# A change to a kernel

A Trainium2 kernel in raw Bass for eight cores. Each change is traced through the code before it is run; then its result is given, and at the end why.

## The inputs

From the reference program:

~~~python
kernel_name = 'mk_early_fusion_d1_tok_img2048_r4_c209aa'
~~~

The reference program's inputs, by name, type and shape, before any split over the cores:

~~~text
x: float32 [8, 192, 64, 2]
txt: float32 [8, 128, 512]
L0_tok_log_dt: float32 [192]
L0_tok_B_ri: float32 [192, 64, 2]
L0_tok_inv_A_real: float32 [192, 64]
L0_tok_A_imag: float32 [192, 64]
L0_attn_Wq: float32 [512, 512]
L0_attn_Wk: float32 [512, 128]
L0_attn_Wv: float32 [512, 128]
L0_attn_Wo: float32 [512, 512]
L0_ffn_w1: float32 [2048, 512]
L0_ffn_b1: float32 [2048]
L0_ffn_w2: float32 [512, 2048]
L0_ffn_b2: float32 [512]
~~~

## The kernel

This version passes the check below. Parts that the changes do not touch are left out, as marked.

~~~python
from contextlib import ExitStack
import numpy as np
import concourse.bass as bass
from concourse import mybir
from concourse.alu_op_type import AluOpType as ALU
ACT = mybir.ActivationFunctionType
AX = mybir.AxisListType
F32 = mybir.dt.float32
BF16 = mybir.dt.bfloat16
I32 = mybir.dt.int32
CORES = 8
P = 128
TOK, TXT, D = 192, 128, 512
SEQ = TOK + TXT
TILES = ((0, P), (P, P), (2 * P, SEQ - 2 * P))
NT = len(TILES)
NS = 64
HEADS, KV, DK = 32, 8, 16
GQ = HEADS // KV
PAIRS = DK // 2
INNER = 2048
KC = D // P
IC = INNER // P
STEP = 32
BLOCKS = D // STEP
HALF = STEP // 2
TAB = TOK // 2
GROUPS, PART = TOK // 64, 16
PARTS = 64 // PART
ROUND = 12582912.0
INV2PI = float(np.float32(1.0 / (2.0 * np.pi)))
TWO_PI = float(np.nextafter(np.float32(2.0 * np.pi), np.float32(0)))
PI_A = 6.28125
PI_B = float(np.float32(int((2.0 * np.pi - PI_A) * 2 ** 22) / 2 ** 22))
PI_C = float(np.float32(2.0 * np.pi - PI_A - PI_B))
LOG2E = float(np.float32(1.0 / np.log(2.0)))
LN2_A = 0.693359375
LN2_B = float(np.float32(np.log(2.0) - LN2_A))
NEG = -1.0e30
TINY = 1.0e-37
def spread(ap, axis, n):
    ap = ap.unsqueeze(axis)
    shape = list(ap.shape)
    shape[axis] = n
    return ap.to_broadcast(shape)
class Chain:
    def __init__(self, engine, sem):
        self.engine, self.sem, self.k = engine, sem, 0
    def link(self, ins):
        self.k += 1
        ins.then_inc(self.sem, 1)
    def wait(self, step=None):
        self.engine.wait_ge(self.sem, self.k if step is None else step)
def make_consts():
# ... lines 55 to 58 left out
    rope = np.stack([cos, sin, sin, cos], axis=1)
    ident = np.eye(P, dtype=np.float32)
    i = np.arange(P)
    hidden = lambda row, col: np.where(col > row, np.float32(NEG), np.float32(0))
    above = hidden(i[:, None], i[None, :])
# ... lines 64 to 79 stand in the diff
            L0_ffn_w1, L0_ffn_b1, L0_ffn_w2, L0_ffn_b2):
    arr = lambda a: np.asarray(a, dtype=np.float32)
    by_parts = lambda a: arr(a).reshape(GROUPS, PARTS, PART, -1).transpose(1, 0, 2, 3).reshape(arr(a).shape)
    modes = lambda a: by_parts(a).reshape(2, TAB, NS).transpose(0, 2, 1).reshape(P, TAB)
    log_dt = np.repeat(by_parts(L0_tok_log_dt).reshape(2, 1, TAB), NS, axis=1).reshape(P, TAB)
# ... lines 85 to 87 left out
    blocks = lambda w, n: np.ascontiguousarray(arr(w).reshape(n, P, -1).transpose(1, 0, 2))
    by_groups = lambda w: arr(w).reshape(KC, 2, GQ, DK, D).transpose(0, 2, 1, 3, 4).reshape(D, D)
    rope, consts = make_consts()
    same = {
        "rope": rope, "consts": consts, "wq": split(L0_attn_Wq), "wk": split(L0_attn_Wk),
        "wv": blocks(L0_attn_Wv, KC), "wo": blocks(by_groups(L0_attn_Wo), KC),
# ... lines 94 to 249 stand in the diff
                for dst, src in tokens_out(b):
                    nc.scalar.copy(dst, src).then_inc(s_kx, 1)
        @block.vector
# ... lines 253 to 262 stand in the diff
                ch.wait()
                ch.link(nc.vector.bn_aggr(mv[:, t, :], stats[:, t, :]))
            dve.wait_ge(s_raw, 16)
            ts("WHOLE", LD, LOG2E, 126.0, ALU.mult, ALU.min)
# ... lines 267 to 489 stand in the diff
                    nc.vector.tensor_copy(dst, src).then_inc(s_kx, 1)
            dve.wait_ge(s_kx, BANKS * GROUPS)
# ... lines 492 to 511 stand in the diff
            for _ in range(CLOCK):
                nc.tensor.matmul(psK[0].rearrange("p r c -> p (r c)"), consts[:, 0:P], consts[:, 0:PART * BLOCKS], start=True, stop=True)
class Heads:
    ROWS = 3 * DK
    def __init__(self, nc, sb, sem, k_rows, q_rows):
# ... lines 517 to 519 left out
        self.s_fill = sem("s_heads_filled")
        self.s_in = [sem(f"s_heads_in{u}") for u in range(3)]
        self.s_stored = [sem(f"s_parts_stored{u}") for u in range(3)]
        self.rows = (KV * PAIRS, P, P)
        self.scratch = [k_rows, q_rows[0:HEADS // 2], q_rows[HEADS // 2:HEADS]]
    def fill(self, pool):
        fills = ((self.k[32:64, :, :], 1.0), (self.k[64:P, :, :].bitcast(F32), 0.0),
                 (self.q[32:64, :, :].bitcast(F32), 0.0), (self.q[64:P, :, :].bitcast(F32), 0.0))
        for n, (rows, value) in enumerate(fills):
            self.nc.gpsimd.memset(rows, value).then_inc(self.s_fill, 1)
# ... lines 530 to 535 left out
    def store_part(self, engine, u, part):
        rows = self.scratch[u][:, part * DK:(part + 1) * DK, :].rearrange("h (c e) t -> h c (e t)", e=2)
        engine.dma_start(rows, self.parts[0:self.rows[u], u, part].rearrange("p e t -> p (e t)")).then_inc(self.s_stored[u], 16)
    def load(self, engine, u):
        engine.wait_ge(self.s_stored[u], 32)
        dst = self.k if u == 0 else self.q[:, (u - 1) * 16:u * 16]
        rows = self.scratch[u].rearrange("h c t -> c h t")
        both, high = (dst[DK:3 * DK], dst[0:DK]) if u == 0 else (dst[0:2 * DK], dst[2 * DK:3 * DK])
        engine.dma_start(both, rows).then_inc(self.s_in[u], 16)
        engine.dma_start(high, rows[0:DK]).then_inc(self.s_in[u], 16)
def project(nc, env, heads, X, signs):
    with ExitStack() as ctx:
        sb = lambda n, s, d=F32: ctx.enter_context(nc.sbuf_tensor(n, s, d))
        sem = lambda n: ctx.enter_context(nc.semaphore(n))
        consts, rope = env["consts"], env["rope"]
        ident = consts[:, 0:P]
        Z, zT = sb("ln1_z", [P, NT, D]), sb("ln1_zt", [P, KC, SEQ])
        stats, mv = env["ln_stats"], env["ln_mv"]
        var, power, rstd = sb("ln1_var", [P, NT]), sb("ln1_power", [P, 2, NT]), sb("ln1_rstd", [P, NT])
# ... lines 555 to 557 left out
        psE = [ctx.enter_context(nc.psum_tensor(f"psE{i}", [P, 2, 512], F32)) for i in range(2)]
        psV = ctx.enter_context(nc.psum_tensor("psV", [P, NT, KV, DK], F32))
        s_ln, s_var, s_rstd, s_z, s_zt, s_zout = (sem(n) for n in ("s_ln1", "s_ln1_var", "s_ln1_rstd", "s_z", "s_z_turned", "s_z_out"))
        s_power, s_qk, s_v = (sem(n) for n in ("s_ln1_power", "s_qk", "s_v"))
# ... lines 562 to 676 left out
                    mm = nc.tensor.matmul(psV[p0:p0 + r, min(t, 2)].rearrange("p g d -> p (g d)"), zT[:, k, t0:t0 + r], env["wv"][:, k, :],
                                          start=(k == 0), stop=(k == KC - 1))
            mm.then_inc(s_v, 1)
def project_heads(nc, env, k, done=None, tiles=range(NT)):
# ... lines 681 to 686 left out
def attention(nc, env, heads, X, signs):
    with ExitStack() as ctx:
        sb = lambda n, s, d=F32: ctx.enter_context(nc.sbuf_tensor(n, s, d))
        sem = lambda n: ctx.enter_context(nc.semaphore(n))
        consts, maskb, identb = env["consts"], env["maskb"], env["identb"]
# ... lines 692 to 694 left out
        R, RM = heads.ROWS, heads.ROWS + 2
# ... lines 696 to 708 left out
        s_mrow, s_kk, s_exp, s_part = [sem(f"s_max_rows{i}") for i in range(KV)], sem("s_scores"), sem("s_exp"), sem("s_max_high")
# ... lines 710 to 724 left out
                    tiles.append(("last", g // 2))
# ... lines 726 to 979 left out
        self.w1, self.w2 = sb("w1_signs", [P, KC, INNER], BF16), sb("w2_signs", [P, IC, D], BF16)
        half = self.CHUNKS // 2
        self.stage, self.sizes = sb("w_stage", [P, self.RING, self.CHUNK]), sb("w_sizes", [P, 2, half])
        self.s_load = [sem(f"s_w_loaded{i}") for i in range(self.RING)]
        self.s_sign, self.s_size = sem("s_w_signs"), sem("s_w_sizes")
        flat = lambda w: w.rearrange("p k n -> p (k n)")
# ... lines 986 to 995 left out
    def size(self, act, i):
        act.wait_ge(self.s_sign, i + 1)
        w, half = self.stage[:, i % self.RING, :], self.CHUNKS // 2
        self.nc.scalar.activation(w, w, ACT.Abs, accum_out=self.sizes[:, i // half, i % half:i % half + 1]).then_inc(self.s_size, 1)
# ... lines 1000 to 1008 left out
def feed_forward(nc, env, signs, X, out):
    QUARTERS = (4, 4, 2)
    FIRST = [sum(QUARTERS[:n]) for n in range(NT + 1)]
    TURNED_0, TURNED_INS = 16, ((0, 1), (1, 0))
    LARGEST_LAST = (0, 0)
    BY_POOL = 1
# ... lines 1015 to 1023 left out
    with ExitStack() as ctx:
        sb = lambda n, s, d=F32: ctx.enter_context(nc.sbuf_tensor(n, s, d))
        sem = lambda n: ctx.enter_context(nc.semaphore(n))
        ident, b1, b2, mv, numbers = env["consts"][:, 0:P], env["b1"], env["b2"], env["ln_mv"], env["numbers"]
# ... lines 1028 to 1049 left out
        turns = [("in", n, 0) for n in range(NT)] + [("inner", n, q) for n in range(NT) for q in range(QUARTERS[n])]
# ... lines 1051 to 1183 left out
            def link(ins):
                ch.link(ins)
                ch.wait()
# ... lines 1187 to 1278 left out
        def _(pe):
# ... lines 1280 to 1317 left out
            def second_layer(n, q):
# ... lines 1319 to 1324 left out
                for c in range(KC * q, KC * q + KC):
                    if n < NT - 1:
                        mm = nc.tensor.matmul(psY[n][:, :], gq[:, n, c, :], signs.w2[:, c, :], start=(c == 0), stop=(c == last))
                    else:
                        for half in range(2):
                            for part in range(2):
                                rows, w = slice(part * HALF_ROWS, (part + 1) * HALF_ROWS), signs.w2[:, half * IC // 2 + c, part * D // 2:(part + 1) * D // 2]
                                mm = nc.tensor.matmul(psY[n][rows, 0:D // 2], gq[:, n, c, half * HALF_ROWS:(half + 1) * HALF_ROWS], w,
                                                      start=(c == 0 and half == 0), stop=(c == last and half == 1))
                if q == QUARTERS[n] - 1:
                    mm.then_inc(s_f2, 1)
# ... lines 1336 to 1347 left out
                    if n == 1 and q == 0:
                        weights_mean(1)
                    if (n, q) in TURN_IN:
                        turn_in(TURN_IN.index((n, q)) + 1)
            for u, part in enumerate(INNER_PARTS):
# ... lines 1353 to 1359 stand in the diff
        X = sb("X", [P, NT, D])
        consts, rope = sb("consts", [P, CONSTS]), sb("rope", [P, 4, SEQ])
        env = {"consts": consts, "rope": rope, "identb": sb("identb", [P, P], BF16), "maskb": sb("maskb", [P, MASKS - P], BF16)}
        for name, w in (("wq", wq), ("wk", wk), ("wv", wv), ("wo", wo)):
            env[name] = sb("sb_" + name, list(w.shape))
        for name in ("s_consts", "s_txt", "s_attn_w", "s_rope"):
            env[name] = sem(name)
        env["ln_stats"], env["ln_mv"] = sb("ln_stats", [P, NT, 6]), sb("ln_mv", [P, NT, 2])
        env["numbers"] = Numbers(nc, sb, sem)
        def loads_early(sp):
            sp.dma_start(consts[:, :], consts_in).then_inc(env["s_consts"], 16)
        def loads_late(sp):
            sp.dma_start(X[TOK - P:P, 1, :], txt[0:2 * P - TOK, :]).then_inc(env["s_txt"], 16)
            for p0 in (0, P // 2):
                sp.dma_start(X[p0:p0 + SEQ - 2 * P, 2, :], txt[2 * P - TOK:TXT, :]).then_inc(env["s_txt"], 16)
            sp.dma_start(rope[:, :, :], rope_in).then_inc(env["s_rope"], 16)
            for name, w in (("wk", wk), ("wq", wq), ("wv", wv), ("wo", wo)):
                dst = env[name]
# ... lines 1378 to 1384 stand in the diff
        env["banks"] = [ctx.enter_context(nc.psum_tensor(f"psP{i}", [P, 512], F32)) for i in range(NT)]
        env["s_bias"], env["s_wo"] = sem("s_bias"), sem("s_projected")
        env["bias_in"] = (b1, b2)
        with ExitStack() as of_heads:
            heads.more(lambda n, s, d=F32: of_heads.enter_context(nc.sbuf_tensor(n, s, d)))
# ... lines 1390 to 1396 stand in the diff
    maps = lay_out(**inputs)
    nc = _bacc.Bacc("TRN2", target_bir_lowering=False, num_devices=CORES)
    args = [nc.dram_tensor("in_" + n, maps[0][n].shape, F32, kind="ExternalInput").ap() for n in _NAMES]
    args.append(nc.dram_tensor("out", (SEQ, D), F32, kind="ExternalOutput").ap())
# ... lines 1401 to 1404 left out
~~~

## The check

Each version is built for the chip and then run in the instruction-level simulator with its race detector on. The run must end, and the outputs must be finite and agree with the reference within bounds. A version can fail by a data race, a semaphore race, a deadlock, NaN or inf, wrong values, a read of memory that it has not written, or a refusal by the build. The simulator fills memory that was never written with NaN and refuses most reads of bytes that still belong to an earlier tile.

## Change 1, to the kernel above

~~~diff
--- before.py
+++ after.py
@@ -64,16 +64,14 @@
     above64 = hidden(i[:, None] % 64, i[None, :64])
     below = above.T
     below64 = hidden(i[None, :64], i[:, None] % 64)
-    re = (i < NS)
-    lanes = np.stack([np.where(re, 0.25, 0.0), np.where(re, -0.25, 0.0), np.where(re, 1.0, -1.0)], axis=1).astype(np.float32)
     order = np.zeros((P, P), np.float32)
     order[i, i - i % STEP + np.where(i % STEP < HALF, HALF + i % STEP, STEP - 1 - i % STEP)] = 1.0
     lower = (i % (2 * DK) < DK)
     halves = np.stack([lower, ~lower], axis=1).astype(np.float32)
-    masks = np.concatenate([ident, above, above64, below, below64, lanes, order, halves], axis=1)
+    masks = np.concatenate([ident, above, above64, below, below64, order, halves], axis=1)
     return np.ascontiguousarray(rope.astype(np.float32)), np.ascontiguousarray(masks.astype(np.float32))
 MASKS = P + 2 * (P + 64)
-LANES, ORDER = MASKS, MASKS + 3
+ORDER = MASKS
 HALVES = ORDER + P
 CONSTS = HALVES + 2
 def lay_out(x, txt, L0_tok_log_dt, L0_tok_B_ri, L0_tok_inv_A_real, L0_tok_A_imag, L0_attn_Wq, L0_attn_Wk, L0_attn_Wv, L0_attn_Wo,
@@ -94,156 +92,111 @@
         "w1": blocks(arr(L0_ffn_w1).T, KC), "w2": blocks(arr(L0_ffn_w2).T, IC),
         "b1": np.ascontiguousarray(arr(L0_ffn_b1)), "b2": np.ascontiguousarray(arr(L0_ffn_b2)),
     }
-    on_lanes = lambda a: np.tile(a, (2, 1))
-    same["lanes"] = np.ascontiguousarray(np.stack([on_lanes(by_parts(L0_tok_inv_A_real).T), np.tile(by_parts(L0_tok_log_dt), (P, 1))], axis=1))
     maps = []
     for core in range(CORES):
         own = {"ssm": np.ascontiguousarray(np.stack(shared + parts(arr(x)[core]), axis=1)), "txt": np.ascontiguousarray(arr(txt)[core])}
         maps.append({**same, **own})
     return maps
-def state_space(nc, env, ssm_in, lanes_in, X, heads):
+MAGNITUDE = 0x7FFFFFFF
+def state_space(nc, env, ssm_in, X, heads):
     with ExitStack() as ctx:
         sb = lambda n, s, d=F32: ctx.enter_context(nc.sbuf_tensor(n, s, d))
         sem = lambda n: ctx.enter_context(nc.semaphore(n))
         consts = env["consts"]
         raw = sb("ssm_raw", [P, 7, TAB])
-        LD, IA, AI, BR, BI, CR, CI = (raw[:, j, :] for j in range(7))
-        names = ("dt", "RA", "AR", "WP", "K1", "T0", "MR", "MI", "CBR", "CBI", "D2", "RD", "E1", "TH", "S1", "SH", "SH2",
-                 "C1", "EM", "RE", "IM", "QR", "QI", "QA", "QB", "MX", "MN", "T", "CA", "RC", "AT", "SW", "W0", "W1", "W2", "W3", "W4", "W5",
-                 "A0", "A1", "A2", "U16", "K16", "POLY", "REST", "WHOLE", "SIGN", "NEGR")
-        small = sb("ssm_small", [P, len(names), TAB])
-        S = {n: small[:, j, :] for j, n in enumerate(names)}
+        LD, AI, BR, BI, C = raw[:, 0, :], raw[:, 2, :], raw[:, 3, :], raw[:, 4, :], raw[:, 5:7, :]
+        single = ("WHOLE", "REST", "POLY", "dt", "WP", "K1", "T0", "ARA", "AR", "E1", "TH", "EM", "RA2", "AI2", "D2", "RD",
+                  "K16", "U16", "R16", "K32", "R32", "X17", "R17", "PHI", "SH")
+        pairs = ("EX", "PM", "PX", "CB", "NM", "NX", "M", "G", "TRI", "RR", "FF", "AA", "EMX", "SHX", "TS", "PQ", "QX", "Q")
+        small, wide = sb("ssm_small", [P, len(single), TAB]), sb("ssm_pairs", [P, len(pairs), 2, TAB])
+        S = {n: small[:, j, :] for j, n in enumerate(single)} | {n: wide[:, j] for j, n in enumerate(pairs)}
+        RA = S["EX"][:, 1, :]
         power = sb("ssm_power", [P, TAB], I32)
-        quarter = sb("ssm_quarter", [P, 1])
-        turns, blocks, second = sb("ssm_turns", [P, TAB]), sb("ssm_block_turns", [P, TAB]), sb("ssm_second", [P, 2, TAB])
-        both, coef = sb("ssm_both", [P, 2, TOK]), sb("ssm_coef", [P, 2, TOK])
-        lanes, rate = sb("ssm_lanes", [P, 2, TOK]), sb("ssm_rate", [P, 3, TOK])
-        NV, FIRST = HALF + 1, HALF // 2 + 1
-        CHV = (slice(0, FIRST), slice(FIRST, NV))
-        phv, phw = sb("ssm_phv", [P, NV, TOK]), sb("ssm_phw", [P, BLOCKS, TOK])
-        rounded = sb("ssm_rounded", [P, 2, FIRST * TOK])
-        rounded_v = [rounded[:, j, 0:(c.stop - c.start) * TOK].rearrange("p (k h) -> p k h", h=TOK) for j, c in enumerate(CHV)]
-        rounded_w = rounded[:, :, 0:BLOCKS * GROUPS * PART].rearrange("p s (c h) -> p s c h", c=BLOCKS)
-        magv, magw = sb("ssm_magv", [P, STEP, TOK]), sb("ssm_magw", [P, BLOCKS, TOK])
-        V, W = sb("ssm_v", [P, STEP, TOK]), sb("ssm_w", [P, BLOCKS, TOK])
+        turned = sb("ssm_turned", [P, 4, TAB])
+        quarters = sb("ssm_quarters", [P, 2])
+        turns, blocks = sb("ssm_turns", [P, TAB]), sb("ssm_block_turns", [P, TAB])
+        NV, NW = HALF + 1, BLOCKS // 2 + 1
+        CHV = (slice(0, HALF // 2 + 1), slice(HALF // 2 + 1, NV))
+        fv, fw = sb("ssm_fv", [P, 2, NV, TAB]), sb("ssm_fw", [P, 3, NW, TAB])
+        rv, rw = sb("ssm_rv", [P, NV, TAB]), sb("ssm_rw", [P, NW, TAB])
+        magv, magw = sb("ssm_magv", [P, STEP, TAB]), sb("ssm_magw", [P, BLOCKS, TAB])
+        V, W = sb("ssm_v", [P, 2, STEP, TAB]), sb("ssm_w", [P, 2, BLOCKS, TAB])
+        A, B = sb("ssm_a", [P, 2, NW, TAB]), sb("ssm_b", [P, 2, NW, TAB])
         KT = sb("ssm_kt", [GROUPS * STEP, 64, BLOCKS])
         psK = [ctx.enter_context(nc.psum_tensor(f"psK{i}", [P, PART, BLOCKS], F32)) for i in range(PARTS)]
         BANKS, of_bank = 4, BLOCKS // 4
         psX = [ctx.enter_context(nc.psum_tensor(f"psXK{i}", [P, of_bank, GROUPS, STEP], F32)) for i in range(BANKS)]
-        q_v, q_w, flip = (consts[:, LANES + j:LANES + j + 1] for j in range(3))
-        s_raw, s_lanes, s_coefs = sem("s_ssm_rates_in"), sem("s_ssm_lanes_in"), sem("s_ssm_coefs_in")
-        s_dve, s_decay, s_rate2, s_turns, s_blocks = sem("s_ssm_dve"), sem("s_decay"), sem("s_lane_rate"), sem("s_turns"), sem("s_block_turns")
-        s_arate, s_exp, s_sine, s_spread, s_bspread, s_at = (
-            sem(n) for n in ("s_log_decay", "s_small_exp", "s_small_sine", "s_turns_spread", "s_block_turns_spread", "s_arctan"))
-        s_ratio, s_coef, s_cspread, s_quarter = sem("s_ratio"), sem("s_coef_ready"), sem("s_coef_spread"), sem("s_quarter")
-        s_phv, s_phvp, s_blockph, s_magp, s_rnv, s_wrv, s_sinv, s_mag = (sem(n) for n in ("s_phv", "s_phv_pool", "s_block_phases", "s_magnitudes_pool", "s_rnv", "s_wrapped_v", "s_sin_v", "s_magnitudes"))
-        s_magw, s_phw, s_rnw, s_wrw, s_sinw, s_v, s_vp, s_w = (sem(n) for n in ("s_mag_w", "s_phw", "s_rnw", "s_wrapped_w", "s_sin_w", "s_v_ready", "s_v_ready_pool", "s_w_ready"))
+        s_raw, s_coefs, s_quarter, s_dve = sem("s_ssm_rates_in"), sem("s_ssm_coefs_in"), sem("s_quarter"), sem("s_ssm_dve")
+        s_ex, s_rate, s_arate, s_exp, s_turns, s_blocks = (sem(n) for n in ("s_decay", "s_rate", "s_log_decay", "s_small_exp", "s_turns", "s_block_turns"))
+        s_magv, s_magw, s_xv, s_rv, s_wv, s_av, s_sv = (sem(n) for n in ("s_mag_v", "s_mag_w", "s_steps_v", "s_rounded_v", "s_wrapped_v", "s_abs_v", "s_sines_v"))
+        s_xw, s_rw, s_ww, s_aw, s_sw = (sem(n) for n in ("s_steps_w", "s_rounded_w", "s_wrapped_w", "s_abs_w", "s_sines_w"))
+        s_coefph, s_coefsin, s_v, s_w = sem("s_coef_phase"), sem("s_coef_sines"), sem("s_v_ready"), sem("s_w_ready")
         s_kmm, s_kact, s_kdve, s_kturn, s_kx = (sem(n) for n in ("s_k_ready", "s_k_copied_act", "s_k_copied_dve", "s_k_turned", "s_k_rows"))
-        part = [slice(i * GROUPS * PART, (i + 1) * GROUPS * PART) for i in range(PARTS)]
-        BY_DVE, BY_POOL = (0, 1, 2, 3, 4, 9, 10, 11, 12), (5, 6, 7, 8, 13, 14, 15, 16)
-        LATER_STEPS, FROM_ACT = range(1, HALF), HALF + 1 + BLOCKS // 2 + 1
+        HALF_GROUPS = TAB // PART
+        W_UNITS = ((0, 3), (3, 5), (5, 6))
+        K_ORDER = (0, 2, 1, 3)
         CLOCK = 2
         block = ctx.enter_context(nc.Block())
-        def both_lanes(sp, dst, src, done):
-            for ri in range(2):
-                for t in range(2):
-                    sp.dma_start(dst[ri * NS:(ri + 1) * NS, ..., t * TAB:(t + 1) * TAB], src[t * NS:(t + 1) * NS]).then_inc(done, 16)
-        def side_of_v(j, mirrored):
-            side = slice(j * HALF // 2 + mirrored, (j + 1) * HALF // 2 + mirrored)
-            e = slice(j * HALF // 2 + mirrored * HALF, (j + 1) * HALF // 2 + mirrored * HALF)
-            return V[:, e, :], phv[:, side, :], magv[:, e, :]
         def tokens_out(b):
             cols = slice(b * of_bank * STEP, (b + 1) * of_bank * STEP)
             return [(X[p0:p0 + 64, t, cols].rearrange("p (c a) -> p c a", a=STEP), psX[b][0:64, :, j, :]) for j, (p0, t) in enumerate(((0, 0), (64, 0), (0, 1)))]
         @block.sync
         def _(sp):
             sp.dma_start(raw[:, 0:3, :], ssm_in[:, 0:3, :]).then_inc(s_raw, 16)
-            sp.dma_start(lanes[:, :, :], lanes_in).then_inc(s_lanes, 16)
             sp.dma_start(raw[:, 3:7, :], ssm_in[:, 3:7, :]).then_inc(s_coefs, 16)
             env["loads_early"](sp)
-            sp.wait_ge(s_turns, 1)
-            both_lanes(sp, both[:, 0, :], turns, s_spread)
-            sp.wait_ge(s_blocks, 1)
-            both_lanes(sp, both[:, 1, :], blocks, s_bspread)
-            sp.wait_ge(s_coef, 1)
-            both_lanes(sp, coef, second, s_cspread)
             env["loads_late"](sp)
         @block.gpsimd
         def _(pool):
-            tt, ts = nc.gpsimd.tensor_tensor, nc.gpsimd.tensor_scalar
-            nc.gpsimd.memset(quarter[:, :], TWO_PI / 4).then_inc(s_quarter, 1)
-            for e in LATER_STEPS:
-                pool.wait_ge(s_mag, 2 + e)
-                tt(magv[:, e, :], magv[:, 2 * HALF - 1 - e, :], magv[:, 0, :], ALU.mult).then_inc(s_magp, 1)
-            pool.wait_ge(env["s_consts"], 16)
-            pool.wait_ge(s_spread, 64)
-            for k in BY_POOL:
-                ts(phv[:, k, :], both[:, 0, :], float(k), q_v, ALU.mult, ALU.add).then_inc(s_phvp, 1)
-            pool.wait_ge(s_bspread, 64)
-            for c in range(BLOCKS):
-                ts(phw[:, c, :], both[:, 1, :], float(c), q_w, ALU.mult, ALU.add).then_inc(s_blockph, 1)
-            pool.wait_ge(s_mag, FROM_ACT)
-            for c in range(BLOCKS // 2 + 1, BLOCKS):
-                tt(magw[:, c, :], magw[:, c - BLOCKS // 2, :], magw[:, BLOCKS // 2, :], ALU.mult).then_inc(s_magp, 1)
-            pool.wait_ge(s_magp, len(LATER_STEPS) + BLOCKS // 2 - 1)
-            pool.wait_ge(s_cspread, 64)
-            for i, x in enumerate(part):
-                tt(magw[:, :, x], magw[:, :, x], spread(coef[:, 1, x], 1, BLOCKS), ALU.mult).then_inc(s_magw, 1)
-                if i == 0:
-                    pool.wait_ge(s_sinv, 2)
-                    to, sines, sizes = side_of_v(1, False)
-                    tt(to, sines, sizes, ALU.mult).then_inc(s_vp, 1)
-            pool.wait_ge(s_magw, PARTS)
+            nc.gpsimd.memset(quarters[:, 0:1], TWO_PI / 4).then_inc(s_quarter, 1)
+            nc.gpsimd.memset(quarters[:, 1:2], -TWO_PI / 4).then_inc(s_quarter, 1)
+            pool.wait_ge(s_quarter, 2)
             heads.fill(pool)
             env["numbers"].fill(pool)
         @block.scalar
         def _(act):
+            go = nc.scalar.activation
+            plus, minus = quarters[:, 0:1], quarters[:, 1:2]
             act.wait_ge(s_raw, 16)
-            nc.scalar.activation(S["RA"], IA, ACT.Exp).then_inc(s_decay, 1)
-            act.wait_ge(s_lanes, 16)
-            nc.scalar.activation(rate[:, 0:2, :], lanes[:, :, :], ACT.Exp).then_inc(s_decay, 1)
-            act.wait_ge(s_rate2, 1)
-            for e in [0] + list(range(STEP - 1, HALF - 1, -1)):
+            go(S["EX"], raw[:, 0:2, :], ACT.Exp).then_inc(s_ex, 1)
+            act.wait_ge(s_rate, 1)
+            for e in range(STEP):
                 a = HALF + e if e < HALF else STEP - 1 - e
-                nc.scalar.activation(magv[:, e, :], rate[:, 2, :], ACT.Exp, scale=float(a)).then_inc(s_mag, 1)
+                go(magv[:, e, :], S["ARA"], ACT.Exp, scale=float(a)).then_inc(s_magv, 1)
+            act.wait_ge(s_turns, 1)
+            for j, c in enumerate(CHV):
+                for k in range(c.start, c.stop):
+                    go(fv[:, 1, k, :], turns[:, :], ACT.Copy, scale=float(k)).then_inc(s_xv, 1)
+                act.wait_ge(s_xv, c.stop)
+                go(rv[:, c, :], fv[:, 1, c, :], ACT.Copy, bias=ROUND).then_inc(s_rv, 1)
             act.wait_ge(s_arate, 1)
-            nc.scalar.activation(S["E1"], S["AR"], ACT.Exp).then_inc(s_exp, 1)
-            nc.scalar.activation(S["TH"], S["AR"], ACT.Tanh, scale=0.5).then_inc(s_exp, 1)
-            for c in range(BLOCKS // 2 + 1):
-                nc.scalar.activation(magw[:, c, :], rate[:, 2, :], ACT.Exp, scale=float(STEP * c)).then_inc(s_mag, 1)
-            act.wait_ge(s_turns, 1)
-            nc.scalar.activation(S["SH"], turns[:, :], ACT.Sin, scale=TWO_PI / 2).then_inc(s_sine, 1)
-            nc.scalar.activation(S["S1"], turns[:, :], ACT.Sin, scale=TWO_PI).then_inc(s_sine, 1)
-            def rounding_v(j):
-                c = CHV[j]
-                act.wait_ge(s_phv, sum(k < c.stop for k in BY_DVE))
-                act.wait_ge(s_phvp, sum(k < c.stop for k in BY_POOL))
-                nc.scalar.activation(rounded_v[j], phv[:, c, :], ACT.Copy, bias=ROUND).then_inc(s_rnv, 1)
-            rounding_v(0)
-            act.wait_ge(s_ratio, 1)
-            nc.scalar.activation(S["AT"], S["T"], ACT.Arctan).then_inc(s_at, 1)
-            act.wait_ge(s_quarter, 1)
-            act.wait_ge(s_at, 1)
-            nc.scalar.activation(S["CA"], S["AT"], ACT.Sin, scale=-1.0, bias=quarter[:, :]).then_inc(s_at, 1)
-            rounding_v(1)
-            for j, c in enumerate(CHV):
-                act.wait_ge(s_wrv, j + 1)
-                nc.scalar.activation(phv[:, c, :], phv[:, c, :], ACT.Sin, scale=-TWO_PI).then_inc(s_sinv, 1)
-            def rounding(i):
-                act.wait_ge(s_phw, i + 1)
-                nc.scalar.activation(rounded_w[:, i % 2], phw[:, :, part[i]], ACT.Copy, bias=ROUND).then_inc(s_rnw, 1)
-            def sines(i):
-                act.wait_ge(s_wrw, i + 1)
-                nc.scalar.activation(phw[:, :, part[i]], phw[:, :, part[i]], ACT.Sin, scale=-TWO_PI).then_inc(s_sinw, 1)
-            rounding(0)
-            rounding(1)
-            sines(0)
-            sines(1)
-            for i in range(2, PARTS):
-                rounding(i)
-                sines(i)
-            for i in (0, 2):
-                act.wait_ge(s_kmm, i + 1)
+            go(S["E1"], S["AR"], ACT.Exp).then_inc(s_exp, 1)
+            go(S["TH"], S["AR"], ACT.Tanh, scale=0.5).then_inc(s_exp, 1)
+            act.wait_ge(s_blocks, 1)
+            for k in range(NW):
+                go(fw[:, 1, k, :], blocks[:, :], ACT.Copy, scale=float(k)).then_inc(s_xw, 1)
+            act.wait_ge(s_xw, NW)
+            go(rw[:, :, :], fw[:, 1], ACT.Copy, bias=ROUND).then_inc(s_rw, 1)
+            act.wait_ge(s_quarter, 2)
+            act.wait_ge(s_coefph, 2)
+            go(S["SH"], turns[:, :], ACT.Sin, scale=TWO_PI / 2).then_inc(s_coefsin, 1)
+            go(turned[:, 1, :], S["FF"][:, 0, :], ACT.Sin, scale=TWO_PI).then_inc(s_coefsin, 1)
+            go(turned[:, 2, :], S["FF"][:, 1, :], ACT.Sin, scale=-TWO_PI).then_inc(s_coefsin, 1)
+            go(turned[:, 0::3, :], S["AA"], ACT.Sin, scale=-TWO_PI, bias=plus).then_inc(s_coefsin, 1)
+            act.wait_ge(s_av, 2)
+            go(fv[:, 0], fv[:, 0], ACT.Sin, scale=-TWO_PI, bias=plus).then_inc(s_sv, 1)
+            go(fv[:, 1], fv[:, 1], ACT.Sin, scale=-TWO_PI).then_inc(s_sv, 1)
+            act.wait_ge(s_aw, 1)
+            go(fw[:, 2], fw[:, 0], ACT.Sin, scale=TWO_PI, bias=minus).then_inc(s_sw, 1)
+            go(fw[:, 1], fw[:, 1], ACT.Sin, scale=-TWO_PI).then_inc(s_sw, 1)
+            act.wait_ge(s_sw, 1)
+            go(fw[:, 0], fw[:, 0], ACT.Sin, scale=-TWO_PI, bias=plus).then_inc(s_sw, 1)
+            for e in range(BLOCKS):
+                c = BLOCKS // 2 + e if e < BLOCKS // 2 else BLOCKS - 1 - e
+                go(magw[:, e, :], S["ARA"], ACT.Exp, scale=float(STEP * c)).then_inc(s_magw, 1)
+            for n in (0, 1, 2):
+                i = K_ORDER[n]
+                act.wait_ge(s_kmm, n + 1)
                 nc.scalar.copy(KT[:, i * PART:(i + 1) * PART, :], psK[i][0:GROUPS * STEP]).then_inc(s_kact, 1)
             for b in (0, 1):
                 act.wait_ge(s_kturn, b + 1)
@@ -253,10 +206,16 @@
         def _(dve):
             ch = Chain(dve, s_dve)
             g = lambda x: S[x] if isinstance(x, str) else x
-            tt = lambda o, a, b, op: ch.link(nc.vector.tensor_tensor(g(o), g(a), g(b), op))
-            ts = lambda o, a, s1, s2, op0, op1=None: ch.link(
-                nc.vector.tensor_scalar(g(o), g(a), s1, s2, op0) if op1 is None else nc.vector.tensor_scalar(g(o), g(a), s1, s2, op0, op1))
-            stt = lambda o, a, s, b, op0, op1: ch.link(nc.vector.scalar_tensor_tensor(out=g(o), in0=g(a), scalar=s, in1=g(b), op0=op0, op1=op1))
+            def tt(o, a, b, op):
+                ch.link(nc.vector.tensor_tensor(g(o), g(a), g(b), op))
+                return ch.k
+            def ts(o, a, s1, s2, op0, op1=None):
+                ch.link(nc.vector.tensor_scalar(g(o), g(a), s1, s2, op0) if op1 is None else nc.vector.tensor_scalar(g(o), g(a), s1, s2, op0, op1))
+                return ch.k
+            def stt(o, a, s, b, op0, op1):
+                ch.link(nc.vector.scalar_tensor_tensor(out=g(o), in0=g(a), scalar=s, in1=g(b), op0=op0, op1=op1))
+                return ch.k
+            two = lambda x: spread(g(x), 1, 2)
             stats, mv = env["ln_stats"], env["ln_mv"]
             def statistics(t):
                 ch.link(nc.vector.bn_stats(stats[:, t, :], X[:, t, :]))
@@ -267,223 +226,152 @@
             ch.wait()
             ts("WHOLE", "WHOLE", -126.0, ROUND, ALU.max, ALU.add)
             ch.wait()
-            ts("WHOLE", "WHOLE", ROUND, None, ALU.subtract)
-            ch.wait()
-            stt("REST", "WHOLE", -LN2_A, LD, ALU.mult, ALU.add)
+            last = ts("WHOLE", "WHOLE", ROUND, None, ALU.subtract)
+            dve.wait_ge(s_ex, 1)
+            nc.vector.scalar_tensor_tensor(out=S["ARA"], in0=S["EX"][:, 0, :], scalar=-1.0, in1=RA, op0=ALU.mult, op1=ALU.mult).then_inc(s_rate, 1)
+            ch.wait(last)
+            last = stt("REST", "WHOLE", -LN2_A, LD, ALU.mult, ALU.add)
             ts(power[:, :], "WHOLE", 127.0, None, ALU.add)
-            ch.wait()
-            stt("REST", "WHOLE", -LN2_B, "REST", ALU.mult, ALU.add)
+            ch.wait(last)
+            last = stt("REST", "WHOLE", -LN2_B, "REST", ALU.mult, ALU.add)
+            ch.wait(last)
+            last = ts("POLY", "REST", 1.0 / 5040.0, None, ALU.mult)
             ts(power[:, :], power[:, :], 23, None, ALU.logical_shift_left)
-            ch.wait()
-            ts("POLY", "REST", 1.0 / 5040.0, None, ALU.mult)
-            dve.wait_ge(s_decay, 2)
-            nc.vector.scalar_tensor_tensor(out=rate[:, 2, :], in0=rate[:, 0, :], scalar=-1.0, in1=rate[:, 1, :], op0=ALU.mult, op1=ALU.mult).then_inc(s_rate2, 1)
             dve.wait_ge(s_coefs, 16)
-            ch.wait()
-            stt("POLY", "POLY", 1 / 720.0, "REST", ALU.add, ALU.mult)
-            last = ch.k
-            tt("W0", CR, BR, ALU.mult)
-            ch.wait(last)
-            stt("POLY", "POLY", 1 / 120.0, "REST", ALU.add, ALU.mult)
-            last = ch.k
-            tt("W1", CI, BI, ALU.mult)
-            ch.wait(last)
-            stt("POLY", "POLY", 1 / 24.0, "REST", ALU.add, ALU.mult)
-            last = ch.k
-            tt("W2", CR, BI, ALU.mult)
-            ch.wait(last)
-            stt("POLY", "POLY", 1 / 6.0, "REST", ALU.add, ALU.mult)
-            last = ch.k
-            tt("W3", CI, BR, ALU.mult)
-            ch.wait(last)
-            stt("POLY", "POLY", 0.5, "REST", ALU.add, ALU.mult)
-            last = ch.k
-            tt("CBR", "W0", "W1", ALU.subtract)
-            ch.wait(last)
-            stt("POLY", "POLY", 1.0, "REST", ALU.add, ALU.mult)
-            last = ch.k
-            tt("CBI", "W2", "W3", ALU.add)
-            ch.wait(last)
-            stt("dt", "POLY", 1.0, power[:, :].bitcast(F32), ALU.add, ALU.mult)
-            last = ch.k
-            tt("W4", "RA", "RA", ALU.mult)
-            ch.wait(last)
-            tt("WP", AI, "dt", ALU.mult)
-            last = ch.k
-            nc.vector.scalar_tensor_tensor(out=S["AR"], in0=S["RA"], scalar=-1.0, in1=S["dt"], op0=ALU.mult, op1=ALU.mult).then_inc(s_arate, 1)
-            ch.wait(last)
-            ts("K1", "WP", INV2PI, ROUND, ALU.mult, ALU.add)
-            last = ch.k
-            tt("W5", AI, AI, ALU.mult)
-            ch.wait(last)
-            ts("K1", "K1", ROUND, None, ALU.subtract)
-            last = ch.k
-            tt("A0", "CBR", "RA", ALU.mult)
-            ch.wait(last)
-            stt("T0", "K1", -PI_A, "WP", ALU.mult, ALU.add)
-            last = ch.k
-            tt("A1", "CBI", AI, ALU.mult)
-            ch.wait(last)
-            stt("T0", "K1", -PI_B, "T0", ALU.mult, ALU.add)
-            last = ch.k
-            tt("D2", "W4", "W5", ALU.add)
-            ch.wait(last)
-            stt("T0", "K1", -PI_C, "T0", ALU.mult, ALU.add)
-            last = ch.k
-            tt("MR", "A0", "A1", ALU.subtract)
-            ch.wait(last)
-            ts("T0", "T0", INV2PI, None, ALU.mult)
-            last = ch.k
-            tt("A2", "CBR", AI, ALU.mult)
-            ch.wait(last)
-            ts("K1", "T0", ROUND, ROUND, ALU.add, ALU.subtract)
-            last = ch.k
-            tt("W3", "CBI", "RA", ALU.mult)
+            ch.wait(last)
+            last = stt("POLY", "POLY", 1 / 720.0, "REST", ALU.add, ALU.mult)
+            tt("PM", C, two(BR), ALU.mult)
+            ch.wait(last)
+            last = stt("POLY", "POLY", 1 / 120.0, "REST", ALU.add, ALU.mult)
+            tt("PX", C, two(BI), ALU.mult)
+            ch.wait(last)
+            last = stt("POLY", "POLY", 1 / 24.0, "REST", ALU.add, ALU.mult)
+            tt("RA2", RA, RA, ALU.mult)
+            ch.wait(last)
+            last = stt("POLY", "POLY", 1 / 6.0, "REST", ALU.add, ALU.mult)
+            tt(S["CB"][:, 0, :], S["PM"][:, 0, :], S["PX"][:, 1, :], ALU.subtract)
+            ch.wait(last)
+            last = stt("POLY", "POLY", 0.5, "REST", ALU.add, ALU.mult)
+            tt(S["CB"][:, 1, :], S["PM"][:, 1, :], S["PX"][:, 0, :], ALU.add)
+            ch.wait(last)
+            last = stt("POLY", "POLY", 1.0, "REST", ALU.add, ALU.mult)
+            tt("AI2", AI, AI, ALU.mult)
+            ch.wait(last)
+            last = stt("dt", "POLY", 1.0, power[:, :].bitcast(F32), ALU.add, ALU.mult)
+            tt("NM", "CB", two(RA), ALU.mult)
+            ch.wait(last)
+            last = tt("WP", AI, "dt", ALU.mult)
+            nc.vector.scalar_tensor_tensor(out=S["AR"], in0=RA, scalar=-1.0, in1=S["dt"], op0=ALU.mult, op1=ALU.mult).then_inc(s_arate, 1)
+            ch.wait(last)
+            last = ts("K1", "WP", INV2PI, ROUND, ALU.mult, ALU.add)
+            ch.wait(last)
+            last = ts("K1", "K1", ROUND, None, ALU.subtract)
+            tt("D2", "RA2", "AI2", ALU.add)
+            ch.wait(last)
+            last = stt("T0", "K1", -PI_A, "WP", ALU.mult, ALU.add)
+            ch.wait(last)
+            last = stt("T0", "K1", -PI_B, "T0", ALU.mult, ALU.add)
+            ch.wait(last)
+            last = stt("T0", "K1", -PI_C, "T0", ALU.mult, ALU.add)
+            ch.wait(last)
+            last = ts("T0", "T0", INV2PI, None, ALU.mult)
+            ch.wait(last)
+            last = ts("K1", "T0", ROUND, ROUND, ALU.add, ALU.subtract)
             ch.wait(last)
             nc.vector.tensor_tensor(turns[:, :], S["T0"], S["K1"], ALU.subtract).then_inc(s_turns, 1)
+            last = tt("NX", "CB", two(AI), ALU.mult)
             dve.wait_ge(s_turns, 1)
-            ts("K16", turns[:, :], float(HALF), None, ALU.mult)
-            ch.wait()
-            tt("MI", "A2", "W3", ALU.add)
-            ts("K1", "K16", ROUND, ROUND, ALU.add, ALU.subtract)
-            ch.wait()
-            tt("U16", "K16", "K1", ALU.subtract)
-            ch.wait()
-            ts("K16", "U16", 2.0, None, ALU.mult)
-            ch.wait()
-            ts("K1", "K16", ROUND, ROUND, ALU.add, ALU.subtract)
-            ch.wait()
-            nc.vector.tensor_tensor(blocks[:, :], S["K16"], S["K1"], ALU.subtract).then_inc(s_blocks, 1)
+            last = ts("K16", turns[:, :], float(HALF), None, ALU.mult)
+            ch.wait(last)
+            last = ts("R16", "K16", ROUND, ROUND, ALU.add, ALU.subtract)
+            tt(S["M"][:, 0, :], S["NM"][:, 0, :], S["NX"][:, 1, :], ALU.subtract)
+            ch.wait(last)
+            last = tt("U16", "K16", "R16", ALU.subtract)
+            tt(S["M"][:, 1, :], S["NM"][:, 1, :], S["NX"][:, 0, :], ALU.add)
+            ch.wait(last)
+            last = ts("K32", "U16", 2.0, None, ALU.mult)
+            mid = ts("X17", "U16", float(HALF + 1), None, ALU.mult)
+            ch.wait(last)
+            last = ts("R32", "K32", ROUND, ROUND, ALU.add, ALU.subtract)
+            ch.wait(mid)
+            mid = ts("R17", "X17", ROUND, ROUND, ALU.add, ALU.subtract)
+            ch.wait(last)
+            nc.vector.tensor_tensor(blocks[:, :], S["K32"], S["R32"], ALU.subtract).then_inc(s_blocks, 1)
+            ch.wait(mid)
+            last = tt("PHI", "X17", "R17", ALU.subtract)
             ch.link(nc.vector.reciprocal(S["RD"], S["D2"]))
+            inverse = ch.k
+            def wrap(f, r, done):
+                nc.vector.scalar_tensor_tensor(out=f, in0=r, scalar=ROUND, in1=f, op0=ALU.subtract, op1=ALU.subtract).then_inc(done, 1)
+            def size(to, f, done):
+                nc.vector.tensor_scalar(to.bitcast(I32), f.bitcast(I32), MAGNITUDE, None, ALU.bitwise_and).then_inc(done, 1)
+            ch.wait(last)
+            tt(S["TRI"][:, 0, :], "PHI", turns[:, :], ALU.add)
+            last = stt(S["TRI"][:, 1, :], turns[:, :], 0.5, "PHI", ALU.mult, ALU.add)
+            ch.wait(last)
+            last = ts("RR", "TRI", ROUND, ROUND, ALU.add, ALU.subtract)
+            ch.wait(inverse)
+            stt("G", "M", -2.0, two("RD"), ALU.mult, ALU.mult)
+            ch.wait(last)
+            nc.vector.tensor_tensor(S["FF"], S["TRI"], S["RR"], ALU.subtract).then_inc(s_coefph, 1)
+            dve.wait_ge(s_coefph, 1)
+            size(S["AA"], S["FF"], s_coefph)
+            for j, c in enumerate(CHV):
+                dve.wait_ge(s_rv, j + 1)
+                wrap(fv[:, 1, c, :], rv[:, c, :], s_wv)
+                dve.wait_ge(s_wv, j + 1)
+                size(fv[:, 0, c, :], fv[:, 1, c, :], s_av)
             dve.wait_ge(s_exp, 2)
             stt("EM", "E1", 1.0, "TH", ALU.add, ALU.mult)
-            def wrap_v(j):
-                c = CHV[j]
-                dve.wait_ge(s_rnv, j + 1)
-                nc.vector.scalar_tensor_tensor(out=phv[:, c, :], in0=rounded_v[j], scalar=ROUND, in1=phv[:, c, :],
-                                               op0=ALU.subtract, op1=ALU.subtract).then_inc(s_wrv, 1)
-            def phase_v():
-                k = next(steps)
-                dve.wait_ge(s_spread, 64)
-                nc.vector.tensor_scalar(phv[:, k, :], both[:, 0, :], float(k), q_v, ALU.mult, ALU.add).then_inc(s_phv, 1)
-            steps = iter(BY_DVE)
-            dve.wait_ge(env["s_consts"], 16)
-            dve.wait_ge(s_sine, 2)
-            tt("SH2", "SH", "SH", ALU.mult)
-            tt("IM", "E1", "S1", ALU.mult)
-            last = ch.k
-            phase_v()
-            ch.wait(last)
-            ts("C1", "SH2", -2.0, 1.0, ALU.mult, ALU.add)
-            tt("W0", "MI", "IM", ALU.mult)
-            last = ch.k
-            phase_v()
-            ch.wait(last)
-            tt("RE", "EM", "C1", ALU.mult)
-            tt("W1", "MR", "IM", ALU.mult)
-            last = ch.k
-            phase_v()
-            ch.wait(last)
-            stt("RE", "SH2", -2.0, "RE", ALU.mult, ALU.add)
-            last = ch.k
-            phase_v()
-            ch.wait(last)
-            tt("W2", "MR", "RE", ALU.mult)
-            tt("W3", "MI", "RE", ALU.mult)
-            last = ch.k
-            phase_v()
-            ch.wait(last)
-            tt("QR", "W2", "W0", ALU.subtract)
-            tt("QI", "W3", "W1", ALU.add)
-            last = ch.k
-            phase_v()
-            ch.wait(last)
-            stt("QA", "QR", -1.0, "QR", ALU.mult, ALU.max)
-            stt("QB", "QI", -1.0, "QI", ALU.mult, ALU.max)
-            last = ch.k
-            phase_v()
-            ch.wait(last)
-            tt("MX", "QA", "QB", ALU.max)
-            tt("MN", "QA", "QB", ALU.min)
-            last = ch.k
-            phase_v()
-            ch.wait(last)
-            ts("W0", "MX", TINY, None, ALU.max)
-            last = ch.k
-            tt("SW", "QB", "QA", ALU.is_gt)
-            ch.wait(last)
-            ch.link(nc.vector.reciprocal(S["W1"], S["W0"]))
-            last = ch.k
-            ts("NEGR", "QR", 0.0, None, ALU.is_lt)
-            phase_v()
-            ch.wait(last)
-            nc.vector.tensor_tensor(S["T"], S["MN"], S["W1"], ALU.mult).then_inc(s_ratio, 1)
-            ts("SIGN", "QI", 0.0, -2.0, ALU.is_lt, ALU.mult)
-            tt("W2", "MX", "RD", ALU.mult)
-            dve.wait_ge(s_at, 1)
-            ts("W0", "AT", -2.0 * INV2PI, 0.25, ALU.mult, ALU.add)
+            dve.wait_ge(s_rw, 1)
+            wrap(fw[:, 1], rw[:, :, :], s_ww)
+            dve.wait_ge(s_ww, 1)
+            size(fw[:, 0], fw[:, 1], s_aw)
+            dve.wait_ge(s_coefsin, 4)
             ch.wait()
-            tt("W0", "W0", "SW", ALU.mult)
-            ch.wait()
-            stt("W1", "AT", INV2PI, "W0", ALU.mult, ALU.add)
-            last = ch.k
-            dve.wait_ge(s_at, 2)
-            ch.link(nc.vector.reciprocal(S["RC"], S["CA"]))
-            ch.wait(last)
-            ts("W3", "W1", -2.0, 0.5, ALU.mult, ALU.add)
-            ch.wait()
-            tt("W3", "W3", "NEGR", ALU.mult)
-            last = ch.k
-            ch.link(nc.vector.scalar_tensor_tensor(out=second[:, 1, :], in0=S["W2"], scalar=2.0, in1=S["RC"], op0=ALU.mult, op1=ALU.mult))
-            ch.wait(last)
-            tt("W1", "W1", "W3", ALU.add)
-            ch.wait()
-            stt("W1", "SIGN", 1.0, "W1", ALU.add, ALU.mult)
-            ch.wait()
-            nc.vector.tensor_tensor(second[:, 0, :], S["W1"], S["U16"], ALU.add).then_inc(s_coef, 1)
-            for j in range(2):
-                wrap_v(j)
-            def table_v(j, mirrored):
-                dve.wait_ge(s_mag, FROM_ACT)
-                dve.wait_ge(s_magp, len(LATER_STEPS))
-                dve.wait_ge(s_sinv, j + 1)
-                to, sines, sizes = side_of_v(j, mirrored)
-                if mirrored:
-                    v = nc.vector.scalar_tensor_tensor(out=to, in0=sines, scalar=flip, in1=sizes, op0=ALU.mult, op1=ALU.mult)
+            tt("EMX", turned[:, 0:2, :], two("EM"), ALU.mult)
+            last = stt("SHX", turned[:, 2:4, :], 2.0, two("SH"), ALU.mult, ALU.mult)
+            ch.wait(last)
+            last = tt("TS", "EMX", "SHX", ALU.add)
+            ch.wait(last)
+            tt("PQ", "TS", two(S["G"][:, 0, :]), ALU.mult)
+            last = tt("QX", "TS", two(S["G"][:, 1, :]), ALU.mult)
+            ch.wait(last)
+            tt(S["Q"][:, 0, :], S["PQ"][:, 0, :], S["QX"][:, 1, :], ALU.subtract)
+            tt(S["Q"][:, 1, :], S["PQ"][:, 1, :], S["QX"][:, 0, :], ALU.add)
+            near, far = slice(0, HALF), slice(HALF, STEP)
+            for n, part in enumerate(("cosines", "sines")):
+                dve.wait_ge(s_sv, n + 1)
+                dve.wait_ge(s_magv, HALF)
+                nc.vector.tensor_tensor(V[:, n, near, :], fv[:, n, 0:HALF, :], magv[:, near, :], ALU.mult).then_inc(s_v, 1)
+                dve.wait_ge(s_magv, STEP)
+                if part == "cosines":
+                    nc.vector.tensor_tensor(V[:, n, far, :], fv[:, n, 1:NV, :], magv[:, far, :], ALU.mult).then_inc(s_v, 1)
                 else:
-                    v = nc.vector.tensor_tensor(to, sines, sizes, ALU.mult)
-                v.then_inc(s_v, 1)
-            def add_phase(i):
-                x = part[i]
-                nc.vector.tensor_tensor(phw[:, :, x], phw[:, :, x], spread(coef[:, 0, x], 1, BLOCKS), ALU.add).then_inc(s_phw, 1)
-            def wrap_w(i):
-                dve.wait_ge(s_rnw, i + 1)
-                nc.vector.scalar_tensor_tensor(out=phw[:, :, part[i]], in0=rounded_w[:, i % 2], scalar=ROUND, in1=phw[:, :, part[i]],
-                                               op0=ALU.subtract, op1=ALU.subtract).then_inc(s_wrw, 1)
-            def table_w(i):
-                dve.wait_ge(s_sinw, i + 1)
-                dve.wait_ge(s_magw, i + 1)
-                x = part[i]
-                nc.vector.tensor_tensor(W[:, :, x], phw[:, :, x], magw[:, :, x], ALU.mult).then_inc(s_w, 1)
-            table_v(0, False)
-            dve.wait_ge(s_cspread, 64)
-            dve.wait_ge(s_blockph, BLOCKS)
-            add_phase(0)
-            add_phase(1)
-            wrap_w(0)
-            table_v(0, True)
-            table_v(1, True)
-            table_w(0)
-            for i in range(1, PARTS):
-                wrap_w(i)
-                if i + 1 < PARTS:
-                    add_phase(i + 1)
-                table_w(i)
+                    nc.vector.scalar_tensor_tensor(out=V[:, n, far, :], in0=fv[:, n, 1:NV, :], scalar=-1.0, in1=magv[:, far, :], op0=ALU.mult, op1=ALU.mult).then_inc(s_v, 1)
+            up, down = slice(0, BLOCKS // 2), slice(BLOCKS // 2, BLOCKS)
+            for n, (u0, u1) in enumerate(W_UNITS):
+                h = slice(u0 * PART, u1 * PART)
+                trig = lambda s0: fw[:, s0:s0 + 2, :, h].rearrange("p s k h -> p (s k) h")
+                by = lambda j: spread(S["Q"][:, j, h], 1, 2 * NW)
+                flat = lambda a: a[:, :, :, h].rearrange("p s k h -> p (s k) h")
+                dve.wait_ge(s_sw, 3)
+                ch.wait()
+                tt(flat(A), trig(0), by(0), ALU.mult)
+                last = tt(flat(B), trig(1), by(1), ALU.mult)
+                ch.wait(last)
+                tt(W[:, :, up, h], A[:, :, 0:NW - 1, h], B[:, :, 0:NW - 1, h], ALU.subtract)
+                last = tt(W[:, :, down, h], A[:, :, 1:NW, h], B[:, :, 1:NW, h], ALU.add)
+                dve.wait_ge(s_magw, BLOCKS)
+                ch.wait(last)
+                nc.vector.scalar_tensor_tensor(out=W[:, 1, up, h], in0=W[:, 1, up, h], scalar=-1.0, in1=magw[:, up, h], op0=ALU.mult, op1=ALU.mult).then_inc(s_w, 1)
+                nc.vector.tensor_tensor(W[:, 0, :, h], W[:, 0, :, h], magw[:, :, h], ALU.mult).then_inc(s_w, 1)
+                nc.vector.tensor_tensor(W[:, 1, down, h], W[:, 1, down, h], magw[:, down, h], ALU.mult).then_inc(s_w, 1)
             dve.wait_ge(env["s_txt"], 48)
             statistics(2)
-            for i in (1, 3):
-                dve.wait_ge(s_kmm, i + 1)
-                nc.vector.tensor_copy(KT[:, i * PART:(i + 1) * PART, :], psK[i][0:GROUPS * STEP]).then_inc(s_kdve, 1)
+            dve.wait_ge(s_kmm, PARTS)
+            i = K_ORDER[PARTS - 1]
+            nc.vector.tensor_copy(KT[:, i * PART:(i + 1) * PART, :], psK[i][0:GROUPS * STEP]).then_inc(s_kdve, 1)
             for b in (2, 3):
                 dve.wait_ge(s_kturn, b + 1)
                 for dst, src in tokens_out(b):
@@ -492,20 +380,26 @@
             statistics(0)
         @block.tensor
         def _(pe):
-            pe.wait_ge(s_v, 3)
-            pe.wait_ge(s_vp, 1)
-            for i in range(PARTS):
-                pe.wait_ge(s_w, i + 1)
-                for r in range(PART):
-                    for j in range(GROUPS):
-                        x = (i * GROUPS + j) * PART + r
-                        mm = nc.tensor.matmul(psK[i][j * STEP:(j + 1) * STEP, r, :], V[:, :, x], W[:, :, x], start=True, stop=True)
-                mm.then_inc(s_kmm, 1)
-            pe.wait_ge(s_kact, PARTS // 2)
-            pe.wait_ge(s_kdve, PARTS // 2)
+            pe.wait_ge(s_v, 4)
+            for n, (u0, u1) in enumerate(W_UNITS):
+                pe.wait_ge(s_w, 3 * (n + 1))
+                for u in range(u0, u1):
+                    for r in range(PART):
+                        h = u * PART + r
+                        for part in range(2):
+                            for t in range(2):
+                                rows, (i, j) = slice(t * NS, (t + 1) * NS), divmod(t * HALF_GROUPS + u, GROUPS)
+                                mm = nc.tensor.matmul(psK[i][j * STEP:(j + 1) * STEP, r, :], V[rows, part, :, h], W[rows, part, :, h],
+                                                      start=(part == 0), stop=(part == 1))
+                                if r == PART - 1 and part == 1 and j == GROUPS - 1:
+                                    mm.then_inc(s_kmm, 1)
+            pe.wait_ge(env["s_consts"], 16)
+            pe.wait_ge(s_kact, PARTS - 1)
+            pe.wait_ge(s_kdve, 1)
             rows = slice(0, GROUPS * STEP)
             for c in range(BLOCKS):
-                mm = nc.tensor.transpose(psX[c // of_bank][0:64, c % of_bank].rearrange("p j a -> p (j a)"), KT[rows, :, c],
+                e = c - BLOCKS // 2 if c >= BLOCKS // 2 else BLOCKS - 1 - c
+                mm = nc.tensor.transpose(psX[c // of_bank][0:64, c % of_bank].rearrange("p j a -> p (j a)"), KT[rows, :, e],
                                          consts[rows, ORDER:ORDER + GROUPS * STEP])
                 if c % of_bank == of_bank - 1:
                     mm.then_inc(s_kturn, 1)
@@ -1353,7 +1247,7 @@
                 for ahead in INNER_PARTS[AHEAD[u - 1] if u else 0:AHEAD[u]]:
                     turn(*ahead)
                 second_layer(*part)
-def build(nc, ssm, lanes, txt, rope_in, consts_in, wq, wk, wv, wo, w1, w2, b1, b2, out):
+def build(nc, ssm, txt, rope_in, consts_in, wq, wk, wv, wo, w1, w2, b1, b2, out):
     with ExitStack() as ctx:
         sb = lambda n, s, d=F32: ctx.enter_context(nc.sbuf_tensor(n, s, d))
         sem = lambda n: ctx.enter_context(nc.semaphore(n))
@@ -1378,7 +1272,7 @@
                 sp.dma_start(dst if len(w.shape) != len(dst.shape) else dst[tuple(slice(None) for _ in w.shape)], w).then_inc(env["s_attn_w"], 16)
         env["loads_early"], env["loads_late"] = loads_early, loads_late
         heads = Heads(nc, sb, sem, nc.dram_tensor("k_rows", (KV, 2 * DK, SEQ), BF16).ap(), nc.dram_tensor("q_rows", (HEADS, 2 * DK, SEQ), BF16).ap())
-        state_space(nc, env, ssm, lanes, X, heads)
+        state_space(nc, env, ssm, X, heads)
         signs = Signs(nc, sb, sem, w1, w2)
         env["b1"], env["b2"], env["b1_halves"] = sb("b1_rows", [P, INNER]), sb("b2_rows", [P, D]), sb("b1_halves", [P, INNER // 2])
         env["att"] = sb("att", [P, KC, SEQ])
@@ -1390,7 +1284,7 @@
             project(nc, env, heads, X, signs)
             attention(nc, env, heads, X, signs)
         feed_forward(nc, env, signs, X, out)
-_NAMES = ("ssm", "lanes", "txt", "rope", "consts", "wq", "wk", "wv", "wo", "w1", "w2", "b1", "b2")
+_NAMES = ("ssm", "txt", "rope", "consts", "wq", "wk", "wv", "wo", "w1", "w2", "b1", "b2")
 def kernel(**inputs):
     import concourse.bacc as _bacc
     from concourse.bass_utils import run_bass_kernel_spmd as _run
~~~

### Trace

1. Hunks in order.
- Constants: the three `lanes` columns leave; `ORDER = MASKS`; `CONSTS` drops by 3.
- `lay_out`, `build` and `_NAMES`: input `lanes` leaves.
- `state_space` buffers: re/im lanes across partitions become a free axis of 2 (`fv`, `V`, `W`, `A`, `B`) or 3 (`fw`), with tables of width TAB = 96; semaphores are renamed.
- SP: the respreading DMAs leave. Pool: only the memsets and fills remain.
- ACT: steps, rounding, sines and magnitudes. DVE: the coefficient chain, wraps and tables.
- PE: K = 64 row halves, accumulated over two parts. Transposes read a permuted block index.

2. Are the constants consistent? MASKS = 128 + 2·192 = 512, the width of ident, above, above64, below and below64, and `order` follows directly. The `_NAMES` order equals `build`'s parameter order without `lanes`, and `same` no longer holds that key. Other uses of `LANES` in omitted lines cannot be seen.

3. Space. The old `magv`, `V` and `magw` take 6144 + 6144 + 3072 words. The new ones take 3072 + 6144 + 1536. `small` plus `wide` is 2400 + 3456 against 4608. `A` and `B` add 3456, while `rounded`, `lanes`, `rate` and `both` leave. The total shrinks. PSUM tensors are unchanged.

4. Does any wait lack its increment? ACT waits s_raw, s_rate, s_turns, s_arate, s_blocks, s_quarter 2, s_coefph 2, s_av 2, s_aw, s_kmm, s_kturn, and its own s_xv, s_xw and s_sw. DVE produces s_rate after s_ex, then s_arate, s_turns, s_blocks and s_coefph (FF gives 1, AA gives 2). Only then does it wait for s_rv 1 and 2, which ACT issues before its s_coefph wait. DVE's s_av 2 precedes its s_exp and s_rw waits, and s_aw precedes s_coefsin 4. ACT needs s_coefph 2 for those four sines and DVE has given it. No cycle arises.

5. Same-engine hazards on DVE, which the Trainium skill says its pipeline drain does not cover. CB0 needs PM and PX: the `ch.wait(last)` on POLY 1/24 has a later count than PX. CB1 is behind the wait on POLY 1.0, before NM. AI2 and RA2 precede D2 by several waits. NX is before K16, whose wait precedes M0. `G` waits `inverse`, whose count follows M1 and RD. TRI waits PHI, RR waits TRI1, FF waits RR. `power` is shifted after the wait on the second REST, whose count is above it. EMX follows a full `ch.wait()`, covering EM and G. Q waits QX. In the W loop another `ch.wait()` covers Q, and the magnitudes wait for the `down` addition. Each consumer has a wait at or beyond its producer.

6. In-place work between ACT and DVE. First chunk k = 0..8: s_xv 9, round, s_rv 1, `wrap` in place, s_wv 1, `size` into fv[:, 0], s_av 1. Second chunk 9..16: s_xv 17, s_rv 2, s_av 2. ACT takes sines only after s_av 2, so DVE's reads of fv[:, 1] are over. For `fw`, slot 2 reads slot 0, and the in-place rewrite of slot 0 waits s_sw 1. ACT is strict FIFO, so the first of the two outstanding increments meets it. Ordered.

7. Is the arithmetic the same function? `wrap` gives round(f) − f = −frac; scale −2π gives sin, and π/2 − 2π|f| gives cos, with arguments within ±π. V's e < 16 has a = 16 + e and phase k = e; e = 16 has a = 15, k = 1 negated; e = 31 has a = 0, k = 16 negated. The sine part carries −1.0 there.

W's e = 0 has c = 8, k = 0; e = 8 has c = 7, k = 1; e = 15 has c = 0, k = 8. The missing phase is 16θ + 8·32θ = 272θ = 17·16θ, which is X17. Agreed.

8. Coefficient. expm1 of the complex argument equals EM·e^{iθ} + 2i·sin(θ/2)·e^{iθ/2}. `turned` 0 and 1 are cos and sin of Φ+θ; 2 and 3 are −sin and cos of Φ+θ/2. EMX and SHX are those two terms. M = CB·(RA + iAI), and −2·M/D2 is 2·CB/A for A = −RA + iAI. Q is TS·G.

For W, trig(0) = (cos, sin) and trig(1) = (sin, −cos). A − B is Q·e^{32ikθ}; its second half is then negated. A + B is the real part and minus the imaginary part of Q·e^{−32ikθ}, so it needs no sign. The sum VrWr − ViWi comes out on both sides.

9. PE. For u = 0, t = 0 gives (i, j) = (0, 0) and t = 1 gives divmod(6, 3) = (2, 0). At u = 2: (0, 2) and (2, 2), raising s_kmm to 1 then 2. At u = 5: (1, 2) and (3, 2), to 3 then 4. That is K_ORDER 0, 2, 1, 3. Columns match `modes`: x = 96t + 16u + r = (3i + j)·16 + r.

Can the row halves meet in one bank? The Trainium skill's PSUM page calls two row tiles in one bank and quadrant a collision. t = 0 writes only psK[0] and psK[1], t = 1 only psK[2] and psK[3]. Each psK is 1 KiB, so even packed in pairs from a bank start the halves would part; real placement is not printed.

Does start clear an open group? Between part 0 and part 1 of one (i, j, r) only the other half's tensor is written. The next r clears bits, not data.

10. Evacuation: ACT copies n = 0, 1, 2 after s_kmm 1, 2, 3, DVE copies psK[3] after 4, and PE waits 3 and 1. `e` is c − 8 or 15 − c, the inverse of step 7. PE now waits s_consts before `consts[rows, ORDER...]`, so the removed DVE and Pool waits leave no unguarded read in this block.

11. Operand legality. `W[:, :, up, h]` has free dims 2, 8, 48: three. The spread Q has 18 and 48. All DVE inputs start at partition 0; PE operands both start at 0 or 64. `MAGNITUDE` is an integer immediate with int32 views. The Trainium skill says bitwise ops pass raw bits and an immediate there is a raw 32-bit pattern. If the builder made it an fp32 2^31, cosines would be wrong; the passing shift by integer 23 uses the same route without deciding this large value. This stays a risk.

12. Early fills: Pool no longer waits for the tables, but `heads.k`, `heads.q` and `numbers` are allocated outside `state_space`. `loads_late` starts earlier into X[64:128, 1] and X tile 2, disjoint from `tokens_out`. W columns written for unit 1 are disjoint from those PE reads for unit 0.

13. Weighing: no fault was followed to the end. The riskiest access is the two-part accumulation from two row halves, closed by `divmod(t * HALF_GROUPS + u, GROUPS)`, which separates their tensors. The leftover doubts are the integer mask and 64-row tiles with 32 columns. The forecast is a pass.

Verdict before the run: it passes the check (chance of passing: 79 in 100).

### Result

The version passed the check.

## Why change 1 passed

A near version failed with a data race:

~~~text
RaceCondition: Serialization hazard (Pool instruction with Q7 core 2 writing SBUF partitions 32-47 then Pool instruction with Q7 core 0 writing SBUF partitions 32-47): the earlier instruction is Pool instruction #6 and engine Pool is only synchronized with Pool instructions through #4 when the current instruction issues; two Q7 cores both reading, or both writing, the same 16 SBUF partitions at the same time can corrupt data and hang the Pool engine (seen on trn2 hardware). Make the Pool engine wait for the earlier instruction's completion before it issues the current one.
Earlier instruction:
[cut]
~~~

From that version to this one:

~~~diff
--- before.py
+++ after.py
@@ -151,4 +151,5 @@
             nc.gpsimd.memset(quarters[:, 0:1], TWO_PI / 4).then_inc(s_quarter, 1)
             nc.gpsimd.memset(quarters[:, 1:2], -TWO_PI / 4).then_inc(s_quarter, 1)
+            pool.wait_ge(s_quarter, 2)
             heads.fill(pool)
             env["numbers"].fill(pool)
~~~

The weak place is Pool's short program. Two memsets cover all 128 partitions of `quarters`, then `heads.fill` starts with `self.k[32:64, :, :]`. Q7 cores count from the operand's start partition. Core 2 therefore writes 32-47 in the `quarters` memsets, and core 0 writes 32-47 in the first fill. Different bytes do not help.

The deciding rule comes from the message: two cores must not both write the same 16 partitions at once. The skill's GPSIMD page adds that consecutive Pool instructions are no barrier between cores, though its warned case is a read of another core's write.

`pool.wait_ge(s_quarter, 2)` closes it. Both memsets increment `s_quarter`, so 2 means both have finished. The near version lacks only this line. Its message names core 2, then core 0, on 32-47, with Pool synchronized through #4 and the earlier instruction #6. The pair's own lines are cut off, so which memset is #6 is not shown. The added line waits for the two `quarters` memsets before any fill, so the earlier instruction is one of them. The first printed fill in which core 0 writes 32-47 is `k[32:64]`.

In the earlier kernel `pool.wait_ge(s_magw, PARTS)` stood before `heads.fill(pool)`. The change removes it with Pool's table work. The later printed fills start at 32 or 64, and among the printed fills each group of 16 partitions is always written by the same core. `numbers.fill` is not printed. Chip behaviour was not run.

The trace in hindsight. The forecast was right. Steps 3 to 9, on space, waits, formulas and row halves, carried it; the recounts agree, among them 48·96 = 4608 old and 2400 + 3456 new words, s_xv 9 and 17, and divmod(6, 3) = (2, 0).

Step 12 left a gap. It noted that Pool no longer waits for the tables but tested only where `heads.k`, `heads.q` and `numbers` are allocated. It never compared Q7 cores across the memsets and fills, nor named `pool.wait_ge(s_quarter, 2)`.

Steps 2, 9 and 12 lean on unprinted lines for `LANES`, bank placement and the `numbers` fill. The run settles, for the simulator only, the doubts of steps 11 and 13 about the integer mask and the 64-row tiles.

To carry over. When a change strips waits or work from the Pool queue, recount the Q7 cores of each neighbouring pair from each operand's start partition.
